# Warp phase re-pipelined: the gather merge of a unit deferred into the next unit's VectorE loop as a generator, with new PE slots for the hidden layer, flow, transposes, outside count and first x part

A Trainium2 kernel in raw Bass, reviewed for correctness before it was run.

## The reference

~~~python
import numpy as np
import jax
import jax.numpy as jnp
def _softmax(x, axis=-1):
    return jax.nn.softmax(x, axis=axis)
def _gelu(x):
    return jax.nn.gelu(x, approximate=True)
def _silu(x):
    return jax.nn.silu(x)
def _sigmoid(x):
    return jax.nn.sigmoid(x)
def _layernorm(x, axis=-1, eps=1e-5):
    m = jnp.mean(x, axis=axis, keepdims=True)
    v = jnp.var(x, axis=axis, keepdims=True)
    return (x - m) / jnp.sqrt(v + eps)
def _scatter_add(tgt, idx, src, axis=0):
    return tgt.at[idx].add(src)
def _segment_sum(src, seg, n):
    return jax.ops.segment_sum(src, seg, n)
kernel_name = 'mk_conv_preact_d2_conv_nhwc256_51bfb6'
def setup_inputs(seed: int = 0):
    np.random.seed(seed)
    _w = jnp.asarray
    def _rec_inputs():
        import jax
        import jax.numpy as jnp
        _gk = jax.random.key(seed)
        x = -0.0003929 + 0.9999 * jax.random.normal(jax.random.fold_in(_gk, 1), (2, 128, 256, 256), jnp.float32)
        return x
    x = _rec_inputs()
    def _L0_conv_setup():
        import jax, jax.numpy as jnp
        import numpy as np
        NUM_HEADS = 4
        key = jax.random.key(seed)
        ks = jax.random.split(key, 5)
        B, T, F, C = (2, 128, 256, 256)
        s = 1.0 / np.sqrt(C)
        return {'x': jax.random.normal(ks[0], (B, T, F, C), jnp.float32), 'w_in': jax.random.normal(ks[1], (3 * C, C), jnp.float32) * s, 'b_in': jax.random.normal(ks[2], (3 * C,), jnp.float32) * 0.01, 'w_out': jax.random.normal(ks[3], (C, C), jnp.float32) * s, 'b_out': jax.random.normal(ks[4], (C,), jnp.float32) * 0.01, 'band': 16}
    _L0_conv_all = _L0_conv_setup()
    _L0_conv_in = {k: v for k, v in _L0_conv_all.items() if k in ('w_in', 'b_in', 'w_out', 'b_out', )}
    del _L0_conv_all
    def _L1_conv_setup():
        import jax, jax.numpy as jnp
        import numpy as np
        B, CIN, COUT, H, W, HEADS = (8, 128, 128, 256, 256, 32)
        CI = COUT // HEADS
        def _conv1x1(x, w, b):
            return jnp.einsum('bchw,oc->bohw', x, w) + b[None, :, None, None]
        def _periodic_bilinear(v, grid):
            N, C, Hi, Wi = v.shape
            gx, gy = (grid[..., 0], grid[..., 1])
            px = jnp.mod(((gx + 1.0) * Wi - 1.0) * 0.5, Wi)
            py = jnp.mod(((gy + 1.0) * Hi - 1.0) * 0.5, Hi)
            x0 = jnp.floor(px)
            y0 = jnp.floor(py)
            wx = px - x0
            wy = py - y0
            x0i = jnp.clip(x0.astype(jnp.int32), 0, Wi - 1)
            y0i = jnp.clip(y0.astype(jnp.int32), 0, Hi - 1)
            x1i = jnp.mod(x0i + 1, Wi)
            y1i = jnp.mod(y0i + 1, Hi)
            vf = v.reshape(N, C, Hi * Wi)
            def gather(yi, xi):
                idx = (yi * Wi + xi).reshape(N, 1, Hi * Wi)
                return jnp.take_along_axis(vf, idx, axis=2).reshape(N, C, Hi, Wi)
            w00 = ((1.0 - wx) * (1.0 - wy))[:, None]
            w01 = (wx * (1.0 - wy))[:, None]
            w10 = ((1.0 - wx) * wy)[:, None]
            w11 = (wx * wy)[:, None]
            return gather(y0i, x0i) * w00 + gather(y0i, x1i) * w01 + gather(y1i, x0i) * w10 + gather(y1i, x1i) * w11
        def _base_grid(Hi, Wi):
            yy, xx = jnp.meshgrid(jnp.linspace(-1.0, 1.0, Hi), jnp.linspace(-1.0, 1.0, Wi), indexing='ij')
            return jnp.stack([xx, yy], axis=-1)
        key = jax.random.key(seed)
        ks = jax.random.split(key, 6)
        s_in = (2.0 / CIN) ** 0.5
        s_mid = (2.0 / COUT) ** 0.5
        return {'u': jax.random.normal(ks[0], (B, CIN, H, W), jnp.float32), 'w_f1': jax.random.normal(ks[1], (COUT, CIN), jnp.float32) * s_in, 'b_f1': jnp.zeros((COUT,), jnp.float32), 'w_f2': jax.random.normal(ks[2], (2 * HEADS, COUT), jnp.float32) * 0.02 * s_mid, 'b_f2': jnp.zeros((2 * HEADS,), jnp.float32), 'w_v': jax.random.normal(ks[3], (COUT, CIN), jnp.float32) * s_in, 'b_v': jnp.zeros((COUT,), jnp.float32)}
    _L1_conv_all = _L1_conv_setup()
    _L1_conv_in = {k: v for k, v in _L1_conv_all.items() if k in ('w_f1', 'b_f1', 'w_f2', 'b_f2', 'w_v', 'b_v', )}
    del _L1_conv_all
    return {
        "x": x,
        "L0_conv_w_in": _L0_conv_in["w_in"],
        "L0_conv_b_in": _L0_conv_in["b_in"],
        "L0_conv_w_out": _L0_conv_in["w_out"],
        "L0_conv_b_out": _L0_conv_in["b_out"],
        "L1_conv_w_f1": _L1_conv_in["w_f1"],
        "L1_conv_b_f1": _L1_conv_in["b_f1"],
        "L1_conv_w_f2": _L1_conv_in["w_f2"],
        "L1_conv_b_f2": _L1_conv_in["b_f2"],
        "L1_conv_w_v": _L1_conv_in["w_v"],
        "L1_conv_b_v": _L1_conv_in["b_v"],
    }
def reference(x, L0_conv_w_in, L0_conv_b_in, L0_conv_w_out, L0_conv_b_out, L1_conv_w_f1, L1_conv_b_f1, L1_conv_w_f2, L1_conv_b_f2, L1_conv_w_v, L1_conv_b_v):
    import jax
    import jax.numpy as jnp
    def _L0_conv_ref(x, w_in, b_in, w_out, b_out, band):
        import jax, jax.numpy as jnp
        import numpy as np
        NUM_HEADS = 4
        B, T, F, C = x.shape
        H = NUM_HEADS
        D = C // H
        x2 = x.reshape(B * T, F, C)
        qkv = x2 @ w_in.T + b_in
        q, k, v = jnp.split(qkv, 3, axis=-1)
        def heads(t):
            return t.reshape(B * T, F, H, D).transpose(0, 2, 1, 3)
        q, k, v = (heads(q), heads(k), heads(v))
        scores = jnp.einsum('bhid,bhjd->bhij', q, k) / jnp.sqrt(jnp.asarray(D, x.dtype))
        i = jnp.arange(F)[:, None]
        j = jnp.arange(F)[None, :]
        keep = jnp.abs(i - j) <= band
        scores = jnp.where(keep, scores, -jnp.inf)
        attn = jax.nn.softmax(scores, axis=-1)
        out = jnp.einsum('bhij,bhjd->bhid', attn, v)
        out = out.transpose(0, 2, 1, 3).reshape(B * T, F, C)
        y = out @ w_out.T + b_out
        return y.reshape(B, T, F, C)
    def _L1_conv_ref(u, w_f1, b_f1, w_f2, b_f2, w_v, b_v):
        import jax, jax.numpy as jnp
        import numpy as np
        B, CIN, COUT, H, W, HEADS = (8, 128, 128, 256, 256, 32)
        CI = COUT // HEADS
        def _conv1x1(x, w, b):
            return jnp.einsum('bchw,oc->bohw', x, w) + b[None, :, None, None]
        def _periodic_bilinear(v, grid):
            N, C, Hi, Wi = v.shape
            gx, gy = (grid[..., 0], grid[..., 1])
            px = jnp.mod(((gx + 1.0) * Wi - 1.0) * 0.5, Wi)
            py = jnp.mod(((gy + 1.0) * Hi - 1.0) * 0.5, Hi)
            x0 = jnp.floor(px)
            y0 = jnp.floor(py)
            wx = px - x0
            wy = py - y0
            x0i = jnp.clip(x0.astype(jnp.int32), 0, Wi - 1)
            y0i = jnp.clip(y0.astype(jnp.int32), 0, Hi - 1)
            x1i = jnp.mod(x0i + 1, Wi)
            y1i = jnp.mod(y0i + 1, Hi)
            vf = v.reshape(N, C, Hi * Wi)
            def gather(yi, xi):
                idx = (yi * Wi + xi).reshape(N, 1, Hi * Wi)
                return jnp.take_along_axis(vf, idx, axis=2).reshape(N, C, Hi, Wi)
            w00 = ((1.0 - wx) * (1.0 - wy))[:, None]
            w01 = (wx * (1.0 - wy))[:, None]
            w10 = ((1.0 - wx) * wy)[:, None]
            w11 = (wx * wy)[:, None]
            return gather(y0i, x0i) * w00 + gather(y0i, x1i) * w01 + gather(y1i, x0i) * w10 + gather(y1i, x1i) * w11
        def _base_grid(Hi, Wi):
            yy, xx = jnp.meshgrid(jnp.linspace(-1.0, 1.0, Hi), jnp.linspace(-1.0, 1.0, Wi), indexing='ij')
            return jnp.stack([xx, yy], axis=-1)
        Bq = u.shape[0]
        hmid = jax.nn.relu(_conv1x1(u, w_f1, b_f1))
        flow = _conv1x1(hmid, w_f2, b_f2)
        value = _conv1x1(u, w_v, b_v)
        flow = flow.reshape(Bq, HEADS, 2, H, W).transpose(0, 1, 3, 4, 2)
        flow = flow.reshape(Bq * HEADS, H, W, 2)
        grid = _base_grid(H, W)[None] + flow
        vh = value.reshape(Bq * HEADS, CI, H, W)
        out = _periodic_bilinear(vh, grid)
        return out.reshape(Bq, COUT, H, W)
    def _gn(v, G=32, eps=1e-5):
        B_, H_, W_, C_ = v.shape
        g = v.reshape(B_, H_, W_, G, C_ // G)
        m = jnp.mean(g, axis=(1, 2, 4), keepdims=True)
        s = jnp.var(g, axis=(1, 2, 4), keepdims=True)
        return ((g - m) / jnp.sqrt(s + eps)).reshape(v.shape)
    def _ln_c(v, eps=1e-6):
        m = jnp.mean(v, axis=-1, keepdims=True)
        s = jnp.var(v, axis=-1, keepdims=True)
        return (v - m) / jnp.sqrt(s + eps)
    def _ln_t(v, eps=1e-5):
        m = jnp.mean(v, axis=-1, keepdims=True)
        s = jnp.var(v, axis=-1, keepdims=True)
        return (v - m) / jnp.sqrt(s + eps)
    def _to_tokens(v):
        B_, H_, W_, C_ = v.shape
        return v.reshape(B_, H_ * W_, C_)
    def _from_tokens(t, like):
        return t.reshape(like.shape)
    x = x + _L0_conv_ref(_gn(x), L0_conv_w_in, L0_conv_b_in, L0_conv_w_out, L0_conv_b_out, 16)
    x = x + _L1_conv_ref(_gn(x), L1_conv_w_f1, L1_conv_b_f1, L1_conv_w_f2, L1_conv_b_f2, L1_conv_w_v, L1_conv_b_v)
    return x
_drawn_inputs = setup_inputs
def setup_inputs(seed=0):
    import zlib
    import numpy as np
    out = dict(_drawn_inputs(seed))
    spreads = {'L1_conv_b_f1': (0.0, 0.1), 'L1_conv_b_f2': (0.0, 0.1), 'L1_conv_b_v': (0.0, 0.1)}
    factors = {}
    for name, (base, spread) in spreads.items():
        noise = np.random.default_rng([zlib.crc32(name.encode()), seed]).standard_normal(out[name].shape)
        drawn = base * np.exp(spread * noise) if base else spread * noise
        out[name] = jnp.asarray(drawn.astype(out[name].dtype))
    for name, factor in factors.items():
        out[name] = (out[name] * factor).astype(out[name].dtype)
    return out
~~~

## The kernel before

This version passed the check below.

Parts that the change does not touch are left out, as marked.

~~~python
import numpy as np
import concourse.bass as bass
from concourse import mybir
from contextlib import ExitStack
def preact_attention_warp_kernel(nc, x, w_in_t, b_in_cols, b_in_v, w_out_t, b_out_rows,
                                 w_f1_t, b_f1_col, w_f2_t, b_f2_rows, w_v_t, b_v_rows,
                                 grid_blocks, window_origins, strip_base, strip_shift, out):
    f32 = mybir.dt.float32
    i32 = mybir.dt.int32
    ALU = mybir.AluOpType
    ACT = mybir.ActivationFunctionType
    X = mybir.AxisListType.X
    ds = bass.ds
    B, T, F, C = x.shape
    P = 128
    NF, NC_ = F // P, C // P
    HEADS, BAND = 4, 16
    D = C // HEADS
    SCALE = float(D) ** -0.5
    WIN = P + 2 * BAND
    WLO = [0, F - WIN]
    MASKED = -1e30
    GROUPS, EPS = 32, 1e-5
    GS = C // GROUPS
    H, W = F, C
    WH = 32
    CI = T // WH
    ENTRY = 4 * CI
    TH = 8
    TABLES = WH // TH
    ROWS = T * F // P
    SR = 16
    SCH = ROWS // SR
    TR = 4
    TCH = H // TR
    UR, UC = 16, 32
    BR = P // UC
    UB = UR // BR
    TX = W // UC
    UNITS = (H // UR) * TX
    WW = 24
    NP, CP = WW // 2, 2
    CH = NP // CP
    XW, YW = 64, UC + 4
    YT = YW + UR - BR
    MARGIN = 16
    XE, YE = W + XW, H + YT
    VR = 16
    NGH = UB * (WH - WW)
    NFB = UB * WW
    PAIRS = UNITS // 2
    PART = 65535 // (16 * NGH)
    PARTS = -(-PAIRS // PART)
    x1 = nc.dram_tensor("x1_scratch", [B, T, F, C], f32).ap()
    tables = [[nc.dram_tensor(f"neighbour_table_{b}_{j}", [H * W * TH, ENTRY], f32).ap()
               for j in range(TABLES)] for b in range(B)]
    windows = [nc.dram_tensor(f"window_table_{b}", [WW, XE, YE * CI], f32).ap() for b in range(B)]
    bf16 = mybir.dt.bfloat16
    ctx = ExitStack()
    with ctx:
        def sb(name, shape, dt=f32):
            return ctx.enter_context(nc.sbuf_tensor(name, shape, dt))
        def sem(name):
            return ctx.enter_context(nc.semaphore(name))
# ... lines 65 to 130 left out
        PSTEP = F + WLO[1]
# ... lines 132 to 151 left out
        SHP = [P, UB, WH, 2]
# ... lines 153 to 176 left out
        bank = [ctx.enter_context(nc.psum_tensor(f"bank{k}", [P, 512], f32)) for k in (0, 1)]
        pair_bank = [ctx.enter_context(nc.psum_tensor(f"banks{k}", [P, 2, 512], f32)) for k in (2, 4)]
        bank += [pair_bank[k // 2][:, k % 2, :] for k in range(4)]
        bank += [ctx.enter_context(nc.psum_tensor(f"bank{k}", [P, 512], f32)) for k in (6, 7)]
        consts_loaded = sem("consts_loaded")
        consts_built = sem("consts_built")
        N_LOADED, N_BUILT = 15 * 16, 4
# ... lines 184 to 225 left out
        res_loaded = [sem(f"res_loaded{k}") for k in range(2)]
        v_loaded = [sem(f"v_loaded{k}") for k in range(2)]
        w_u_ready = sem("w_u_ready")
        hmid_done = sem("hmid_done")
# ... lines 230 to 239 left out
        hy_diff = sem("hy_diff")
        hy_ready = sem("hy_ready")
        hy_chain = sem("hy_chain")
        xrep_done = sem("xrep_done")
        hx_ready = sem("hx_ready")
        act_chain = sem("act_chain")
        window_done = sem("window_done")
        prod_ready = sem("prod_ready")
        reduced = sem("reduced")
        gathered = [[[sem(f"gathered{b}_{part}_{k}") for k in range(2)] for part in range(PARTS)] for b in range(B)]
        refetched = sem("refetched")
        unit_begun = sem("unit_begun")
        merge_begun = sem("merge_begun")
        windows_begun = sem("windows_begun")
        unit_fetched = sem("unit_fetched")
        warped_ready = sem("warped_ready")
        warped_t = sem("warped_t")
        y_ready = sem("y_ready")
        y_stored = [sem(f"y_stored{k}") for k in range(2)]
        warp_chain = sem("warp_chain")
        combine_chain = sem("combine_chain")
        reduced_all = sem("reduced_all")
        CENTRE_LINKS = 12
        CENTRE_MAX = 2.0 ** 20
        HIDDEN_AT, FINISH_AT, FLOW_AT, HATS_AT = 2, 3, 5, 19
        AGAIN = -(-YT // VR)
        N_VSTORES = 3 * (H // VR) + 3 * AGAIN
        ATT_LINKS, TABLE_LINKS, PREP_LINKS, COMBINE_LINKS, STATS_LINKS = 9, 2, 22, 3, (9, 5)
        def scores_of(h, w):
            z = h // 2 * 2 + w
            k, at = (3 + h % 2, z * WIN) if z < 3 else (5, h % 2 * WIN)
            return bank[k][:, at:at + WIN]
        def wait(eng, s, value):
            if not (isinstance(value, int) and value <= 0):
                eng.wait_ge(s, value)
        class Chain:
            def __init__(self, eng, s, base):
                self.eng, self.s, self.base, self.n = eng, s, base, 0
            def link(self, ins):
                self.n += 1
                ins.then_inc(self.s, 1)
                self.eng.wait_ge(self.s, self.base + self.n)
            def later(self, ins):
                self.n += 1
                ins.then_inc(self.s, 1)
                yield
                self.eng.wait_ge(self.s, self.base + self.n)
        def schedule(eng, stats_body, stats_end, front, step, att_loads, table_begin, table_chunk,
                     table_end, warp_begin, warp_unit, warp_end):
            for b in range(B):
# ... lines 290 to 314 left out
                warp_unit(b, 0, 0, 0), warp_unit(b, 0, 1, 0)
                for part, lo, hi in parts(1, PAIRS - 1):
                    with eng.Fori(lo, hi) as i:
                        warp_unit(b, i, 0, part), warp_unit(b, i, 1, part)
                warp_unit(b, PAIRS - 1, 0, PARTS - 1), warp_unit(b, PAIRS - 1, 1, PARTS - 1, last=True)
                warp_end(b)
        def parts(lo, hi):
            for part in range(PARTS):
                a, z = max(lo, part * PART), min(hi, (part + 1) * PART)
                if a < z:
                    yield part, a, z
        def tile_at(c):
            return c // TX, c % TX
        def stats_source(s):
            src = (x if s % 2 == 0 else x1)[s // 2]
            return src.rearrange("t f c -> (t f) c").rearrange("(p r) c -> p r c", p=P)
        block = ctx.enter_context(nc.Block())
        @block.sync
        def _(sp):
# ... lines 334 to 340 left out
            def stats_body(s, i):
                src = stats_source(s)
                if s % 2 and isinstance(i, int) and i == 0:
                    for k in range(2):
                        sp.wait_ge(x1_stored[k], 16 * (T // 2) * (s // 2 + 1))
                for k in range(2):
                    wait(sp, rows_read, s * SCH + 2 * i + k - 1)
                    sp.dma_start(rows_in[:, k], src[:, ds((2 * i + k) * SR, SR), :]).then_inc(rows_loaded[k], 16)
            def load_x(b, t, k):
                sp.dma_start(x_in[:, k], x[b, t].rearrange("(q p) c -> p q c", p=P)).then_inc(x_loaded[k], 16)
            def att_loads(b):
                wait(sp, x1_ready, b * T)
                load_x(b, 0, 0)
                load_x(b, 1, 1)
# ... lines 355 to 405 left out
            def load_windows(b, c, k):
                ty, tx = tile_at(c)
                wait(sp, window_done, (b * UNITS + c - 1) * UB * CH)
                sp.sem_inc(windows_begun, 1)
                with sp.Fori(0, NP) as j:
                    for a in range(2):
# ... lines 412 to 416 left out
                        sp.dma_start(win_v[XW * a:XW * (a + 1), k, ds(j, 1), a, :].rearrange("p a y -> p (a y)"),
                                     src.rearrange("a x y -> (a x) y")).then_inc(v_loaded[k], 16)
            def load_residual(b, c, k):
                ty, tx = tile_at(c)
                sp.dma_start(y_out[:, k].rearrange("p (r c) -> p r c", c=UC),
                             x1[b, :, ds(ty * UR, UR), ds(tx * UC, UC)]).then_inc(res_loaded[k], 16)
            def store_tile(b, pair, k):
                c = 2 * pair + k
                ty, tx = tile_at(c)
                sp.wait_ge(y_ready, b * UNITS + c + 1)
                sp.dma_start(out[b, :, ds(ty * UR, UR), ds(tx * UC, UC)],
                             y_out[:, k].rearrange("p (r c) -> p r c", c=UC)).then_inc(y_stored[k], 16)
                if not (isinstance(c, int) and c + 2 >= UNITS):
                    sp.wait_ge(y_stored[k], 16 * (b * PAIRS + pair + 1))
                    load_residual(b, c + 2, k)
            def warp_begin(b):
                for k in range(2):
                    wait(sp, y_stored[k], 16 * b * PAIRS)
                    load_residual(b, k, k)
                load_w(b, 0, 0)
# ... lines 437 to 440 left out
            def warp_unit(b, pair, k, part, last=False):
# ... lines 442 to 444 left out
                if not (isinstance(c, int) and c + 2 >= UNITS):
                    sp.wait_ge(w_u_ready, b * UNITS + c + 1)
                    load_w(b, c + 2, k)
                if not (isinstance(c, int) and c == 0):
# ... lines 449 to 455 left out
            for k in range(2):
                sp.wait_ge(y_stored[k], 16 * (UNITS // 2) * B)
                sp.wait_ge(x1_stored[k], 16 * (T // 2) * B)
            for k in range(TR):
                sp.wait_ge(table_stored[k], 16 * TABLES * (H // TR) * B)
        @block.gpsimd
        def _(pool):
# ... lines 463 to 486 left out
            def unit(b, pair, k, part):
                m = b * UNITS + 2 * pair + k
                pool.wait_ge(idx_ready, m + 1)
                wait(pool, warped_ready, m - 1)
                pool.sem_inc(unit_begun, 1)
                for u in range(UB):
# ... lines 493 to 521 left out
        def _(dve):
# ... lines 523 to 535 left out
            def stats_end(s):
# ... lines 537 to 547 left out
                dve.wait_ge(averaged, 2 * s + 2)
                dve.tensor_scalar(g_rstd[:, :], bank[1][:, 0:GROUPS], EPS, None, ALU.add).then_inc(var_ready, 1)
                dve.wait_ge(std_ready, s + 1)
                ch.link(dve.reciprocal(g_rstd[:, :], g_rstd[:, :]))
# ... lines 552 to 578 left out
            def step(b, pair, k, last=False):
# ... lines 580 to 602 left out
                dve.wait_ge(y_done, n + 1)
                wait(dve, x1_stored[k], 16 * (b * (T // 2) + pair))
                dve.tensor_tensor(x1_out[:, k], bank[0][:, :].rearrange("p (q c) -> p q c", q=NF), x_bo[:, :, :],
                                  ALU.add).then_inc(x1_ready, 1)
# ... lines 607 to 620 left out
            def table_norm(b, pair, k):
# ... lines 622 to 624 left out
                dve.wait_ge(t_loaded[k], 16 * (b * (TCH // 2) + pair + 1))
                wait(dve, value_done, b * (H + 1) + c * TR - TR)
                ch.link(normalise(ch, t_u[:, k, :, 0:W], t_in[:, k], 2 * b + 1, [P, TR, W]))
                dve.tensor_copy(t_u[:, k, :, W:W + 1], t_u[:, k, :, 0:1]).then_inc(t_u_ready, 1)
            def table_chunk(b, group, j, k):
                pair = 2 * group + j
                c = 2 * pair + k
                if not (isinstance(c, int) and c + 1 >= TCH):
                    table_norm(b, pair + k, 1 - k)
                if b and isinstance(c, int) and c == 0:
                    dve.wait_ge(entry_ready, b * H)
                for r in range(TR):
                    row = c * TR + r
                    dve.wait_ge(value_done, b * (H + 1) + row + 1)
                    wait(dve, table_stored[r], 16 * TABLES * (b * TCH + c))
                    table_top(r, r)
            def table_top(k, slot_bank):
# ... lines 642 to 656 left out
            def find_centres(b):
                ch = Chain(dve, centre_chain, b * CENTRE_LINKS)
                dve.wait_ge(w_loaded[0], 16 * (b * PAIRS + 1))
                dve.wait_ge(vrows_stored, 16 * (b + 1) * N_VSTORES)
                ch.link(dve.memset(win_v[:, :, :, :, :].rearrange("p k j a y -> p (k j a y)"), 0.0))
                mean, rstd = normalised(b, 0, 0)
                ch.link(dve.tensor_tensor(w_u[:, :, :], w_in[:, 0], mean, ALU.subtract))
                dve.tensor_tensor(w_u[:, :, :], w_u[:, :, :], rstd, ALU.mult).then_inc(mean_ready, 1)
                dve.wait_ge(hmid_ready, b * (UNITS + 1) + 1)
                ch.link(dve.tensor_reduce(mean_hmid[:, :], hmid2[0][:, :], X, ALU.add))
                dve.tensor_scalar(mean_rep[:, :], mean_hmid[:, :].to_broadcast([P, P]), 1.0 / (UB * P), None, ALU.mult
                                  ).then_inc(mean_ready, 1)
                dve.wait_ge(mean_done, b + 1)
                cf = centre[:, :, :].rearrange("p h d -> p (h d)")
                ci = centre_i[:, :, :].rearrange("p h d -> p (h d)")
                ch.link(dve.tensor_tensor(cf, bank[6][:, 0:2 * WH], bf2[:, :], ALU.add))
                ch.link(dve.tensor_scalar(cf, cf, W / 2.0, None, ALU.mult))
                ch.link(dve.tensor_scalar(cf, cf, -CENTRE_MAX, CENTRE_MAX, ALU.max, ALU.min))
                ch.link(dve.tensor_copy(ci, cf))
# ... lines 676 to 685 left out
            def prep(b, pair, k):
                c = 2 * pair + k
                ty, tx = tile_at(c)
                m = b * UNITS + c
                ch = Chain(dve, warp_chain, m * PREP_LINKS)
                dve.wait_ge(w_loaded[k], 16 * (b * PAIRS + pair + 1))
                mean, rstd = normalised(b, k, tx)
                yield from ch.later(dve.tensor_tensor(w_u[:, :, :], w_in[:, k], mean, ALU.subtract))
                dve.tensor_tensor(w_u[:, :, :], w_u[:, :, :], rstd, ALU.mult).then_inc(w_u_ready, 1)
                yield
                yield from ch.later(dve.tensor_scalar(x_bias_t[:, k, :], x_bias[:, :], shift[:, ds(tx, 1)], None, ALU.add))
                dve.wait_ge(flow_done, m + 1)
                flat = "p u h d -> p (u h d)"
                yield from ch.later(dve.tensor_tensor(pos[:, :, :, :].rearrange("p u h d -> p u (h d)"),
                                          bank[6][:, 0:UB * 2 * WH].rearrange("p (u e) -> p u e", u=UB),
                                          bf2[:, :].unsqueeze(1).to_broadcast([P, UB, 2 * WH]), ALU.add))
                pf = pos[:, :, :, :].rearrange(flat)
                yield from ch.later(dve.tensor_scalar(pf, pf, W / 2.0, None, ALU.mult))
                for d in range(2):
                    last = dve.tensor_tensor(pos[:, :, :, d], pos[:, :, :, d],
                                             grid[:, ds(c * UB, UB), d].unsqueeze(2).to_broadcast([P, UB, WH]),
                                             ALU.add)
                yield from ch.later(last)
                for d in range(2):
                    last = dve.tensor_tensor(rel[:, :, :, d], pos[:, :, 0:WW, d],
                                             centre[:, 0:WW, d].unsqueeze(1).to_broadcast([P, UB, WW]), ALU.subtract)
                yield from ch.later(last)
                first = far_off[:, :, :, :]
                for u in range(UB):
                    last = dve.tensor_tensor(rel[:, u], rel[:, u],
                                             tile_origin(c, u).to_broadcast([P, WW, 2]), ALU.subtract)
                yield from ch.later(last)
                wait(dve, reduced, (m - 1) * UB * CH)
                for u in range(UB):
                    if u:
                        yield
                    last = dve.tensor_tensor(hy[:, k, u, :].rearrange("p (h y) -> p h y", y=YW),
                                             rel[:, u, :, 1].unsqueeze(2).to_broadcast([P, WW, YW]),
                                             row_no[:, :].unsqueeze(1).to_broadcast([P, WW, YW]), ALU.subtract)
                last.then_inc(hy_diff, 1)
                yield
                for u in range(UB):
                    last = dve.tensor_tensor(first[:, u], rel[:, u],
                                             half_window[:, :].unsqueeze(1).to_broadcast([P, WW, 2]), ALU.subtract)
                yield from ch.later(last)
                ff = first.rearrange(flat)
                yield from ch.later(dve.scalar_tensor_tensor(ff, ff, -1.0, ff, ALU.mult, ALU.max))
                for u in range(UB):
                    last = dve.tensor_tensor(first[:, u], first[:, u],
                                             half_window[:, :].unsqueeze(1).to_broadcast([P, WW, 2]), ALU.is_ge)
                yield from ch.later(last)
                yield from ch.later(dve.tensor_tensor(out_f[:, :, :], first[:, :, :, 0], first[:, :, :, 1], ALU.max))
                dve.tensor_copy(outside[:, k], out_f[:, :, :])
                dve.tensor_reduce(any_out[:, :], out_f[:, :, :].rearrange("p u h -> p (u h)"), X, ALU.add
                                  ).then_inc(outside_ready, 1)
                yield
                ii, fl, ov, fr, cm = (t[:, :, :, :].rearrange(flat) for t in (pos_i, flo, over, frac, comp))
                yield from ch.later(dve.tensor_copy(ii, pf))
                yield from ch.later(dve.tensor_copy(fl, ii))
                yield from ch.later(dve.tensor_tensor(ov, fl, pf, ALU.is_gt))
                yield from ch.later(dve.tensor_tensor(fl, fl, ov, ALU.subtract))
                yield from ch.later(dve.tensor_tensor(fr, pf, fl, ALU.subtract))
                yield from ch.later(dve.tensor_copy(ii, fl))
                yield from ch.later(dve.tensor_scalar(ii, ii, W - 1, None, ALU.bitwise_and))
                yield from ch.later(dve.tensor_copy(ov, ii))
                yield from ch.later(dve.scalar_tensor_tensor(idx_f[:, :, :], over[:, :, :, 0], float(TH),
                                                 head_no[:, :].unsqueeze(1).to_broadcast([P, UB, WH]),
                                                 ALU.mult, ALU.add))
                yield from ch.later(dve.scalar_tensor_tensor(idx_f[:, :, :], over[:, :, :, 1], float(W * TH),
                                                 idx_f[:, :, :], ALU.mult, ALU.add))
                yield from ch.later(dve.tensor_scalar(cm, fr, -1.0, 1.0, ALU.mult, ALU.add))
                for dy, wy in enumerate((comp, frac)):
                    for dx, wx in enumerate((comp, frac)):
                        yield
                        dve.tensor_tensor(wts[:, k, :, :, dy, dx], wy[:, :, :, 1], wx[:, :, :, 0], ALU.mult)
                dve.tensor_copy(idx[:, k], idx_f[:, :, :]).then_inc(idx_ready, 1)
                assert ch.n == PREP_LINKS, ch.n
            def take_count(m, k):
                dve.wait_ge(counted, m + 1)
                dve.tensor_copy(flag[0:1, k:k + 1], bank[6][0:1, 256:257]).then_inc(flag_ready, 1)
            def tile_origin(c, u):
                return origin[:, ds(c * UB + u, 1), :]
            def warp_begin(b):
                find_centres(b)
                for _ in prep(b, 0, 0):
                    pass
                take_count(b * UNITS, 0)
            def finish(b, pair, k):
                m = b * UNITS + 2 * pair + k
                dve.wait_ge(warped_t, m + 1)
                dve.wait_ge(res_loaded[k], 16 * (b * PAIRS + pair + 1))
                dve.tensor_tensor(y_out[:, k], bank[7][:, :], y_out[:, k], ALU.add).then_inc(y_ready, 1)
            def warp_end(b):
                finish(b, PAIRS - 1, 1)
            def warp_unit(b, pair, k, part, last=False):
                c = 2 * pair + k
                m = b * UNITS + c
                steps = iter(()) if last else prep(b, pair + k, 1 - k)
                dve.wait_ge(hy_ready, m + 1)
                for q in range(UB * CH):
                    u, g = q // CH, q % CH
                    n = m * UB * CH + q
                    dve.wait_ge(window_done, n + 1)
                    heads = slice(g * 2 * CP, (g + 1) * 2 * CP)
                    hats = hy[:, k, u, heads.start * YW:heads.stop * YW].rearrange("p (j y) -> p j y", j=CP)
                    dve.tensor_tensor(prod[:, q % 2, :].rearrange("p (j y c) -> p j y c", j=CP, c=CI),
                                      pair_bank[q % 2][:, :, 0:2 * YW * CI].rearrange("p j (y c) -> p j y c", c=CI),
                                      hats.unsqueeze(3).to_broadcast([P, CP, 2 * YW, CI]), ALU.mult
                                      ).then_inc(prod_ready, 1)
                    for _ in range(1 if q < 3 else 0 if q < FLOW_AT + 3 else 3):
                        next(steps, None)
                    dve.wait_ge(prod_ready, n + 1)
                    dve.tensor_reduce(warped[:, k, u, heads, :],
                                      prod[:, q % 2, :].rearrange("p (h y c) -> p h c y", y=YW, c=CI), X, ALU.add
                                      ).then_inc(reduced, 1)
                    if q == FINISH_AT + 3 and not (isinstance(c, int) and c == 0):
                        finish(b, pair - 1 + k, 1 - k)
                for _ in steps:
                    pass
                if not last:
                    take_count(m + 1, 1 - k)
                ch = Chain(dve, combine_chain, m * COMBINE_LINKS)
                dve.wait_ge(gathered[b][part][k], 16 * NGH * (pair - part * PART + 1))
                dve.wait_ge(unit_fetched, m + 1)
                for lo, hi, dst in ((WW, WH, warped[:, k]), (0, WW, gout)):
                    n = hi - lo
                    four = gprod[:, 0:UB * n, :]
                    for u in range(UB):
                        ins = dve.tensor_tensor(four[:, u * n:(u + 1) * n].rearrange("p h (n c) -> p (h n) c", c=CI),
                                                near[:, k, u, lo:hi].rearrange("p h (n c) -> p (h n) c", c=CI),
                                                wts[:, k, u, lo:hi].rearrange("p h y x -> p (h y x)").unsqueeze(2)
                                                .to_broadcast([P, n * 4, CI]), ALU.mult)
                    ch.link(ins)
                    for u in range(UB):
                        ins = dve.tensor_reduce(dst[:, u, lo:hi, :],
                                                four[:, u * n:(u + 1) * n].rearrange("p h (n c) -> p h c n", c=CI),
                                                X, ALU.add)
                    if lo:
                        ch.link(ins)
                    else:
                        ins.then_inc(reduced_all, 1)
                        dve.wait_ge(reduced_all, m + 1)
                        dve.sem_inc(merge_begun, 1)
                for u in range(UB):
                    ins = dve.copy_predicated(warped[:, k, u, 0:WW, :],
                                              outside[:, k, u].unsqueeze(2).to_broadcast([P, WW, CI]), gout[:, u])
                ins.then_inc(warped_ready, 1)
                assert ch.n == COMBINE_LINKS, ch.n
            schedule(dve, stats_body, stats_end, front, step, nothing, table_begin, table_chunk,
                     table_end, warp_begin, warp_unit, warp_end)
        @block.tensor
        def _(pe):
            pe.wait_ge(consts_loaded, N_LOADED)
            pe.wait_ge(consts_built, N_BUILT)
            def nothing(*a, **k):
                pass
            def stats_end(s):
                for k, src in enumerate((part_mean, spread)):
                    pe.wait_ge(part_ready, 2 * s + k + 1)
                    nc.tensor.matmul(bank[1][:, 0:GROUPS], averager[:, :], src[:, :], start=True, stop=True
                                     ).then_inc(averaged, 1)
            def front(b, pair, k):
                n = b * T + 2 * pair + k
                pe.wait_ge(x_loaded[k], 16 * (b * (T // 2) + pair + 1))
                wait(pe, x1_ready, n - 1)
                for c in range(NC_):
                    for q in range(NF):
# ... lines 853 to 868 left out
            def step(b, pair, k, last=False):
                n = b * T + 2 * pair + k
                pe.wait_ge(qk_ready, 4 * (n + 1))
                for h, w in ((0, 0), (1, 0), (0, 1), (1, 1), (2, 0), (3, 0), (2, 1), (3, 1)):
                    lo = h % 2 * D
                    if (h, w) == (3, 1):
                        pe.wait_ge(scores_done, 4 * n + 3)
                    ins = nc.tensor.matmul(scores_of(h, w), qk[lo:lo + D, h // 2, w * P:(w + 1) * P],
                                           qk[lo:lo + D, 2 + h // 2, WLO[w]:WLO[w] + WIN], start=True, stop=True)
                    if h >= 2:
                        ins.then_inc(scores_done, 1)
                if not last:
                    front(b, pair + k, 1 - k)
                for h in range(HEADS):
# ... lines 883 to 887 left out
                    for w in range(2):
                        for j in range(2):
                            at = j * F + w * P
                            base = w * PSTEP - (WLO[w] if w else 0) + j * P
                            ins = nc.tensor.transpose(bank[3 + h % 3][:, at:at + P], prob[:, h, base:base + P],
                                                      ident[:, :])
                    ins.then_inc(pt_done, 1)
                pe.wait_ge(v_ready, n + (1 if last else 2))
                for h in range(HEADS):
                    pe.wait_ge(pt_ready[h % 2], 2 * n + h // 2 + 1)
                    lo = h % 2 * D
                    for j in range(2):
                        ins = nc.tensor.matmul(bank[1][lo:lo + D, h // 2 * F:(h // 2 + 1) * F],
                                               v[:, k, j, h * D:(h + 1) * D], pt[:, h, j, :],
                                               start=(j == 0), stop=(j == 1))
# ... lines 903 to 917 left out
            def table_chunk(b, group, j, k):
# ... lines 919 to 921 left out
                for r in range(TR):
                    wait(pe, top_ready, b * (H + 1) + c * TR + r - TR + 1)
                    values(t_u[:, k, r, :], r)
            def table_end(b):
# ... lines 926 to 932 left out
            def find_centres(b):
                if b:
                    pe.wait_ge(flag_ready, b * UNITS)
                hidden(mean_ready, 2 * b + 1)
                pe.wait_ge(mean_ready, 2 * b + 2)
                nc.tensor.matmul(bank[6][:, 0:2 * WH], mean_rep[:, :], wf2[:, :], start=True, stop=True
                                 ).then_inc(mean_done, 1)
            def hidden_layer(b, c):
                m = b * UNITS + c
                wait(pe, flag_ready, m)
                hidden(w_u_ready, m + 1)
            def flow(b, c, k):
                m = b * UNITS + c
                pe.wait_ge(hmid_ready, m + b + 2)
                for u in range(UB):
                    ins = nc.tensor.matmul(bank[6][:, u * 2 * WH:(u + 1) * 2 * WH], hmid2[k][:, u * P:(u + 1) * P],
                                           wf2[:, :], start=True, stop=True)
                ins.then_inc(flow_done, 1)
            def count_outside(b, c):
                m = b * UNITS + c
                pe.wait_ge(outside_ready, m + 1)
                nc.tensor.matmul(bank[6][0:1, 256:257], any_out[:, :], ones_col[:, :], start=True, stop=True
                                 ).then_inc(counted, 1)
            def transposes(b, c, k):
                m = b * UNITS + c
                pe.wait_ge(warped_ready, m + 1)
                for u in range(UB):
                    ins = nc.tensor.transpose(bank[7][:, u * P:(u + 1) * P],
                                              warped[:, k, u].rearrange("p h c -> p (h c)"), ident[:, :])
                ins.then_inc(warped_t, 1)
            def x_part(n, q, k):
                u, g = q // CH, q % CH
                wait(pe, hx_ready, n - 1)
                nc.tensor.matmul(bank[q % 2][:, 0:CP * P], ones_rows[:, :],
                                 base_rows[:, :, :].rearrange("p j n -> p (j n)"), start=True, stop=False)
                for j in range(CP):
                    ins = nc.tensor.matmul(bank[q % 2][:, j * P:(j + 1) * P], wrep[:, g * CP + j, :],
                                           hmid2[k][:, u * P:(u + 1) * P], start=False, stop=j == CP - 1)
                ins.then_inc(xrep_done, 1)
            def window_part(n, q, k):
                u, g = q // CH, q % CH
                pe.wait_ge(hx_ready, n + 1)
                wait(pe, prod_ready, n - 1)
                for j in range(CP):
                    ins = nc.tensor.matmul(pair_bank[q % 2][:, j, 0:2 * YW * CI].rearrange("p (a y) -> p a y", a=2),
                                           hx[:, q % 2, j, :],
                                           win_v[:, k, g * CP + j, :, u * BR * CI:u * BR * CI + YW * CI],
                                           start=True, stop=True)
                ins.then_inc(window_done, 1)
            def warp_begin(b):
                find_centres(b)
                hidden_layer(b, 0)
                flow(b, 0, 0)
                count_outside(b, 0)
            def warp_unit(b, pair, k, part, last=False):
                c = 2 * pair + k
                m = b * UNITS + c
                pe.wait_ge(v_loaded[k], 16 * WW * (b * PAIRS + pair + 1))
                n = m * UB * CH
                x_part(n, 0, k)
                for q in range(UB * CH):
                    if q + 1 < UB * CH:
                        x_part(n + q + 1, q + 1, k)
                    window_part(n + q, q, k)
                    if q == HIDDEN_AT and not last:
                        hidden_layer(b, c + 1)
                    if q == FINISH_AT and not (isinstance(c, int) and c == 0):
                        transposes(b, c - 1, 1 - k)
                    if q == FLOW_AT and not last:
                        flow(b, c + 1, 1 - k)
                if not last:
                    count_outside(b, c + 1)
            def warp_end(b):
                transposes(b, UNITS - 1, 1)
            schedule(pe, nothing, stats_end, front, step, nothing, nothing, table_chunk, table_end,
                     warp_begin, warp_unit, warp_end)
        @block.scalar
        def _(act):
            act.wait_ge(consts_loaded, N_LOADED)
            def nothing(*a, **k):
                pass
            def stats_end(s):
                act.wait_ge(var_ready, s + 1)
                nc.scalar.activation(g_rstd[:, :], g_rstd[:, :], ACT.Sqrt).then_inc(std_ready, 1)
            def normalise(b, t):
                n = b * T + t
                act.wait_ge(xt_done, n + 1)
                wait(act, v_done, n)
                wait(act, qk_done, 4 * n)
                if isinstance(t, int) and t == 0:
                    act.wait_ge(stats_ready, 2 * b + 1)
                for c in range(NC_):
                    nc.scalar.activation(xn[:, c, :], bank[0][:, c * F:(c + 1) * F], ACT.Identity,
                                         bias=att_shift[:, b, c:c + 1], scale=att_scale[:, b, c:c + 1]
                                         ).then_inc(xn_ready, 1)
            def biases(b, t):
# ... lines 1029 to 1042 left out
            def step(b, pair, k, last=False):
# ... lines 1044 to 1046 left out
                exps(n, 1)
                if not last:
                    normalise(b, t + 1)
                exps(n, 2)
                exps(n, 3)
                if not last:
                    biases(b, t + 1)
                for h in (0, 2):
# ... lines 1055 to 1060 left out
            def stores_before(group):
                return 3 * group + 3 * (min(group, AGAIN) if isinstance(group, int) else AGAIN)
            def lower(b, row, k):
                act.wait_ge(top_ready, b * (H + 1) + row + 1)
# ... lines 1065 to 1067 left out
            def table_chunk(b, group, j, k):
                pair = 2 * group + j
                c = 2 * pair + k
                for r in range(TR):
                    if r or not (isinstance(c, int) and c == 0):
                        lower(b, c * TR + r, r)
                    else:
                        act.wait_ge(top_ready, b * (H + 1) + 1)
                    if j == 0 and k == 0 and r == 0:
                        wait(act, vrows_stored, 16 * (b * N_VSTORES + stores_before(group)))
                    slot = (2 * j + k) * TR + r
                    for q in range(2):
# ... lines 1080 to 1088 left out
            def hat_y(b, c, k):
                m = b * UNITS + c
                act.wait_ge(hy_diff, m + 1)
                both = hy[:, k].rearrange("p u e -> p (u e)")
# ... lines 1093 to 1100 left out
            def hat_x(b, c, k, q):
                n = (b * UNITS + c) * UB * CH + q
                g = q % CH
                act.wait_ge(xrep_done, n + 1)
                wait(act, window_done, n - 1)
                for j in range(CP):
                    ins = nc.scalar.activation(hx[:, q % 2, j, :], bank[q % 2][:, j * P:(j + 1) * P], ACT.Abs,
# ... lines 1108 to 1148 left out
def kernel(**inputs):
# ... lines 1150 to 1154 left out
    P = 128
# ... lines 1156 to 1172 left out
    args = [nc.dram_tensor(f"in_{n}", v.shape, _mybir.dt.from_np(v.dtype), kind="ExternalInput").ap()
            for n, v in arrays.items()]
    args.append(nc.dram_tensor("out", a["x"].shape, _mybir.dt.float32, kind="ExternalOutput").ap())
# ... lines 1176 to 1179 left out
~~~

## The change

The merge of gathered neighbours used to run as a block at the end of each unit, while PE and ScalarE drained. It becomes a generator, `combine`, whose seven pieces are interleaved with the window products of the following unit. The remaining prep steps follow it. On PE, the next unit's first `x_part` is issued before the current unit's last window. The outside count moves inside the loop, so the gathers' flag is ready earlier and the engines stay busy across unit boundaries.

~~~diff
--- before.py
+++ after.py
@@ -260,9 +260,10 @@
         combine_chain = sem("combine_chain")
         reduced_all = sem("reduced_all")
         CENTRE_LINKS = 12
         CENTRE_MAX = 2.0 ** 20
-        HIDDEN_AT, FINISH_AT, FLOW_AT, HATS_AT = 2, 3, 5, 19
+        HIDDEN_AT, FLOW_AT, FINISH_AT, COUNT_AT, HATS_AT = 3, 6, 12, 18, 19
+        NORM_STEPS, COMBINE_STEPS = 3, 7
         AGAIN = -(-YT // VR)
         N_VSTORES = 3 * (H // VR) + 3 * AGAIN
         ATT_LINKS, TABLE_LINKS, PREP_LINKS, COMBINE_LINKS, STATS_LINKS = 9, 2, 22, 3, (9, 5)
         def scores_of(h, w):
@@ -723,8 +724,9 @@
                                              rel[:, u, :, 1].unsqueeze(2).to_broadcast([P, WW, YW]),
                                              row_no[:, :].unsqueeze(1).to_broadcast([P, WW, YW]), ALU.subtract)
                 last.then_inc(hy_diff, 1)
                 yield
+                wait(dve, warped_ready, m - 1)
                 for u in range(UB):
                     last = dve.tensor_tensor(first[:, u], rel[:, u],
                                              half_window[:, :].unsqueeze(1).to_broadcast([P, WW, 2]), ALU.subtract)
                 yield from ch.later(last)
@@ -775,13 +777,17 @@
                 dve.wait_ge(warped_t, m + 1)
                 dve.wait_ge(res_loaded[k], 16 * (b * PAIRS + pair + 1))
                 dve.tensor_tensor(y_out[:, k], bank[7][:, :], y_out[:, k], ALU.add).then_inc(y_ready, 1)
             def warp_end(b):
+                for _ in combine(b, PAIRS - 1, 1):
+                    pass
                 finish(b, PAIRS - 1, 1)
             def warp_unit(b, pair, k, part, last=False):
                 c = 2 * pair + k
                 m = b * UNITS + c
+                first = isinstance(c, int) and c == 0
                 steps = iter(()) if last else prep(b, pair + k, 1 - k)
+                ends = iter(()) if first else combine(b, pair - 1 + k, 1 - k)
                 dve.wait_ge(hy_ready, m + 1)
                 for q in range(UB * CH):
                     u, g = q // CH, q % CH
                     n = m * UB * CH + q
@@ -791,40 +797,52 @@
                     dve.tensor_tensor(prod[:, q % 2, :].rearrange("p (j y c) -> p j y c", j=CP, c=CI),
                                       pair_bank[q % 2][:, :, 0:2 * YW * CI].rearrange("p j (y c) -> p j y c", c=CI),
                                       hats.unsqueeze(3).to_broadcast([P, CP, 2 * YW, CI]), ALU.mult
                                       ).then_inc(prod_ready, 1)
-                    for _ in range(1 if q < 3 else 0 if q < FLOW_AT + 3 else 3):
+                    if q < NORM_STEPS:
                         next(steps, None)
+                    elif q < NORM_STEPS + COMBINE_STEPS:
+                        next(ends, None)
+                    else:
+                        for _ in range(3):
+                            next(steps, None)
                     dve.wait_ge(prod_ready, n + 1)
                     dve.tensor_reduce(warped[:, k, u, heads, :],
                                       prod[:, q % 2, :].rearrange("p (h y c) -> p h c y", y=YW, c=CI), X, ALU.add
                                       ).then_inc(reduced, 1)
-                    if q == FINISH_AT + 3 and not (isinstance(c, int) and c == 0):
+                    if q == FINISH_AT + 3 and not first:
                         finish(b, pair - 1 + k, 1 - k)
+                    if q == COUNT_AT + 3 and not last:
+                        take_count(m + 1, 1 - k)
                 for _ in steps:
                     pass
-                if not last:
-                    take_count(m + 1, 1 - k)
-                ch = Chain(dve, combine_chain, m * COMBINE_LINKS)
                 dve.wait_ge(gathered[b][part][k], 16 * NGH * (pair - part * PART + 1))
                 dve.wait_ge(unit_fetched, m + 1)
+            def combine(b, pair, k):
+                m = b * UNITS + 2 * pair + k
+                ch = Chain(dve, combine_chain, m * COMBINE_LINKS)
                 for lo, hi, dst in ((WW, WH, warped[:, k]), (0, WW, gout)):
                     n = hi - lo
                     four = gprod[:, 0:UB * n, :]
                     for u in range(UB):
                         ins = dve.tensor_tensor(four[:, u * n:(u + 1) * n].rearrange("p h (n c) -> p (h n) c", c=CI),
                                                 near[:, k, u, lo:hi].rearrange("p h (n c) -> p (h n) c", c=CI),
                                                 wts[:, k, u, lo:hi].rearrange("p h y x -> p (h y x)").unsqueeze(2)
                                                 .to_broadcast([P, n * 4, CI]), ALU.mult)
-                    ch.link(ins)
+                        if not lo and u == UB // 2 - 1:
+                            yield
+                    yield from ch.later(ins)
                     for u in range(UB):
                         ins = dve.tensor_reduce(dst[:, u, lo:hi, :],
                                                 four[:, u * n:(u + 1) * n].rearrange("p h (n c) -> p h c n", c=CI),
                                                 X, ALU.add)
+                        if not lo and u == UB // 2 - 1:
+                            yield
                     if lo:
-                        ch.link(ins)
+                        yield from ch.later(ins)
                     else:
                         ins.then_inc(reduced_all, 1)
+                        yield
                         dve.wait_ge(reduced_all, m + 1)
                         dve.sem_inc(merge_begun, 1)
                 for u in range(UB):
                     ins = dve.copy_predicated(warped[:, k, u, 0:WW, :],
@@ -983,26 +1001,29 @@
                 find_centres(b)
                 hidden_layer(b, 0)
                 flow(b, 0, 0)
                 count_outside(b, 0)
+                x_part(b * UNITS * UB * CH, 0, 0)
             def warp_unit(b, pair, k, part, last=False):
                 c = 2 * pair + k
                 m = b * UNITS + c
-                pe.wait_ge(v_loaded[k], 16 * WW * (b * PAIRS + pair + 1))
                 n = m * UB * CH
-                x_part(n, 0, k)
                 for q in range(UB * CH):
                     if q + 1 < UB * CH:
                         x_part(n + q + 1, q + 1, k)
+                    elif not last:
+                        x_part(n + q + 1, 0, 1 - k)
+                    if q == 0:
+                        pe.wait_ge(v_loaded[k], 16 * WW * (b * PAIRS + pair + 1))
                     window_part(n + q, q, k)
                     if q == HIDDEN_AT and not last:
                         hidden_layer(b, c + 1)
                     if q == FINISH_AT and not (isinstance(c, int) and c == 0):
                         transposes(b, c - 1, 1 - k)
                     if q == FLOW_AT and not last:
                         flow(b, c + 1, 1 - k)
-                if not last:
-                    count_outside(b, c + 1)
+                    if q == COUNT_AT and not last:
+                        count_outside(b, c + 1)
             def warp_end(b):
                 transposes(b, UNITS - 1, 1)
             schedule(pe, nothing, stats_end, front, step, nothing, nothing, table_chunk, table_end,
                      warp_begin, warp_unit, warp_end)
~~~

## The check

The check is the build for the chip, then a run in the instruction-level simulator with its race detector on. The run must end, and the outputs must be finite and agree with the reference within bounds. The ways it can end:

A. it passes
B. a data race: two accesses to the same memory (SBUF, PSUM or DRAM) that nothing orders, a PSUM bank conflict among them
C. a semaphore race: a wait that different increments can meet, or an increment or clear that is not ordered with a wait and can change what the wait sees
D. deadlock or hang: instructions wait on each other for ever, whether the build finds the cycle, the simulator stops, or the run times out
E. NaN or inf turns up in an output or on the way
F. wrong values: finite, but they differ from the reference by more than the check allows
G. a read of memory that was never written or still holds another tile's data, or an access out of bounds
H. the build refuses the kernel: no space, an operand or instruction that the hardware rules do not allow, or a check of the builder such as low-precision accumulation
I. the chip stops the program with an error

## The review, before the run

Sizes: UB=4, CH=6, so q runs 0..23. UNITS=128, PAIRS=64, PARTS=1.

**Generator counts.** `combine` yields six times: two for lo=24, two in the lo=0 products, two in the lo=0 reduces. The seventh `next` runs the merge, so `COMBINE_STEPS = 7` at q=3..9 exhausts it. Links are 3, matching `COMBINE_LINKS`. `prep` needs 33 nexts. It gets 3 at q=0..2 and 3 per trip from q=10, so it ends at q=19. `hy_diff` falls at q=12, `outside_ready` at q=14, `idx_ready` at q=19.

**Deadlock, iteration m.** `window_part(n)` waits for `prod_ready` n-1, so PE at q is at most about two products ahead.
- Hidden at PE 3 needs `w_u_ready` from DVE q=1. Flow at PE 6 is needed at DVE q=10.
- Transposes at PE 12 need `warped_ready` from DVE q=9. `finish` at DVE q=15 needs them.
- Count at PE 18 needs DVE q=14. `take_count` is at DVE q=21.
- Each wait points to an earlier slot.
- Pool unit m+1 needs `idx_ready` (q=19), `warped_ready >= m` (q=9) and the flag (q=21), all in iteration m. DVE waits for that unit only at the end of iteration m+1.
- SP's `store_tile` now waits until q=15 instead of q=6. Nothing needed in between comes after it in the visible SP code.

**Double buffers under the later merge.** `combine(m-1)` uses parity 1-k, the parity that `prep(m+1)` rewrites.
- `outside` is rewritten at q=14 and `wts` at q=18..19. Both follow the merge at q=9 and the added `wait(dve, warped_ready, m - 1)`.
- The Trainium skill's VectorE page says same-engine order alone does not protect dependent data. That wait replaces the order formerly given by `finish` at q=6.
- `near`: Pool's `wait(pool, warped_ready, m - 1)` holds unit m+1's gathers until `combine(m-1)` has merged.
- `near` is read only after the `gathered` and `unit_fetched` waits that close the previous iteration.
- - `idx` and `flag` of unit m-1 are free after those same `gathered` and `unit_fetched` waits.
- `gprod` and `gout`: chain links and `reduced_all` separate writes from reads, as before.
- `warped[1-k]`: transposed at PE q=12. `finish` waits for `warped_t` before unit m+1 reduces into it.

**PSUM.**
- Bank 7: `transposes(m-1)` waits on `combine(m-1)`, which follows `finish(m-2)` in DVE order.
- Bank 6: hidden waits `flag_ready`, flow waits `hmid_ready`, count waits `outside_ready` (after the `pos` read). The order is unchanged.
- Banks 0/1: the early `x_part(n + q + 1, 0, 1 - k)` waits `hx_ready` n+23, so hat 22 has left bank 0. 24 is even, so parity carries over units.
- - In `warp_begin`, `x_part` follows waits on `hmid_ready` and `outside_ready`, which cover ScalarE's and DVE's attention-phase reads of bank 0. The bank-collision rule of the skill's PSUM page is met.

**Early x part's inputs.** `hmid2[1-k]` was already awaited by flow. `x_part` does not read `win_v`, so moving the `v_loaded` wait to just before `window_part(0)` is sound. `x_bias_t` still reaches ScalarE through `xrep_done`, after the count.

**Ends.** c=0 has no `ends` and no finish. Unit 127 is merged in `warp_end` before its `finish`, and PE's `warp_end` waits for it. `xrep_done` remains 24 per unit. For b=1, `prep` at m=128 waits for 127 merges, and 128 exist.

**Numerics.** The arithmetic and its order within a unit are unchanged.

**Least trust.** The allocations are not shown. `w_u` is now live (q=0 until PE's hidden layer) while `combine` first writes `gprod` at q=3. Had they shared storage, the old order would have hidden it. The wait before `far_off` suggests that scratch overlaps were considered. Second is the Fori body that now ends in bare waits, with no instruction after them.

Chances: A 85, B 6, C 2, D 3, E 0.5, F 1.5, G 1, H 1, I 0.

Forecast: A

## The result

The version passed the check.

## Which parts matter

Each of these was run through the same check:

- the change without its part at lines 996 to 1004 (from `window_part(n + q, q, k)`) of the kernel before: failed with a data race ("RaceCondition: Single-core race (core 0) / READ(space_b) without proper synchronization with prior op WRITE(space_b) that updates v_loaded0 to 16, but this READ only waited on v_loaded0 >= 0. The prior op is SDMA packets on HWDGE queue of SP (qSPDynamicHW) engines 0,1,2,3,4,5,6,7,8,9,10,11,12,13,14,15 (#1453 on engine 0). / Prior Instruction I-886 :  SP DMACopy out=[dt.float32@space_b_set:R[SP_tmp_864][[12288, 64], [1, 192]], R64[SP_bcreg0_lo:SP_bcreg0_hi]] in=[dt.float32@window_table_0_set:R[SP_tmp_884][[1216, 64], [1, 192]], R64[SP_bcreg0_lo:SP_bcreg0_")

## Why

The pass comes from several rearrangements that each keep an order the old layout had. One of them is supported by a run; the others follow from the printed lines.

**Windows into PE.** SP's DMAs write `win_v` and `window_part` reads it. The old wait at the top of `warp_unit` is gone, and its replacement is `if q == 0: pe.wait_ge(v_loaded[k], 16 * WW * (b * PAIRS + pair + 1))`. There are 24 DMAs per tile, so each tile adds 384.

The run without the part at lines 996 to 1004 bears on this. It failed with a race: the read of `space_b` "only waited on v_loaded0 >= 0". That part also held the early `x_part` and the moved count, so the run does not isolate the wait, but the message names exactly the semaphore that the wait uses. The early `x_part` may stand before the wait because it reads `wrep`, `hmid2` and row constants, not `win_v`.

**The deferred merge.** `combine` yields six times, so the seventh `next`, at q=9, runs `copy_predicated` and raises `warped_ready`. The count must not be below seven, since the code has `for _ in steps:` but no such drain for `ends`. With six steps the merge would never run in the loop. PE would then stop at its transposes after window 12, and VectorE at q=12 on the added `warped_ready` wait in `prep` (not run).

**Slot order between PE and VectorE.** On PE, the transposes at `FINISH_AT` = 12 wait for the merge, which VectorE issues at q=9. VectorE's product there needs only windows up to 9, and PE has issued those before it waits.

Left at the old value 3, PE would stop after window 3. VectorE would wait at q=4 for window 4 and never reach the merge, a deadlock (not run). The count holds likewise: `outside_ready` at q=14, PE's count at 18, `take_count` at q=21.

**Buffers of the other parity.** In the iteration of unit m, `combine` still reads `outside`, `wts` and `near` of unit m-1, while `prep` (`outside`, `wts`) and the gathers (`near`) rewrite that parity for unit m+1.
- `outside` is rewritten at q=14 and `wts` at q=18 and 19, after the added wait. `finish`, which used to order this at q=6, now runs at q=15, too late for `outside`. The added wait states this order outright. PE's order also gives it: window 13 is issued after the transposes' wait on `warped_ready`, and VectorE waits for window 13 before its `prep` steps at q=13. No run left the wait out.
- For unit m+1, Pool's `wait(pool, warped_ready, m - 1)` means the merge of unit m-1 is done before `near` is gathered into again.
- `combine` reads `near` only after the `gathered` and `unit_fetched` waits that end the previous iteration.

**Early x part.** `x_part(n + q + 1, 0, 1 - k)` writes bank 0 for product n+24. Its `hx_ready` wait is for n+23, so hat 22, the last reader of bank 0, is done. There are 24 products per unit, so bank parity survives the unit boundary; an odd count would break it. `hmid2[1 - k]` was already awaited by `flow` at q=6. `x_part` in `warp_begin` starts the chain for unit 0.

**Last unit.** `warp_end` runs `combine(b, PAIRS - 1, 1)` before `finish`, so every unit is merged once.

**Not settled.** Apart from the one part, no piece was left out in a run, so the slot arithmetic is derived, and whether the added `warped_ready` wait is needed is open. ScalarE's warp loop, parts of SP and Pool, and the allocations are not printed. The message names `space_b` where the code writes `win_v`, which suggests that buffers are views of larger storage. That no other view collides rests on the pass alone. Nothing shown measures any gain in speed.

## On a chip

The pass does not show that the new schedule is faster. The TensorE page of the Trainium skill says PE's clock depends on how long it sits idle, so whether the denser stream helps needs a profile on a chip. No chip run is shown for correctness either.

## The review in hindsight

The forecast was right. What decided it was the slot arithmetic: 33 `next` calls for `prep` and seven for `combine`, each set against PE's q, followed by a check of the parity buffers that the later merge keeps alive.

The run with a part left out bears on one sentence: "moving the `v_loaded` wait to just before `window_part(0)` is sound". That was correct, but it got half a line. The review did not say that this wait is the only thing in the printed code that orders SP's loads before PE's reads, which makes it the line to protect in later edits.

The place it trusted least, storage shared between `w_u` and the merge's scratch, gave no race in the passing run. The name `space_b` in the tool message makes the general worry about shared storage reasonable, though the review could not check it from the lines printed.

## What to carry to other kernels

When work is hoisted above a wait so that it can start early, find every later reader that the wait protected and check that the wait still stands before the first of them; here the run without the part that held the moved wait failed with a data race. When a consumer is deferred into the next iteration, list each double buffer it still reads and find what orders that buffer's next write after the read, rather than rest on issue order on one engine.
